# A change to a kernel

A Trainium2 kernel in raw Bass. Each change is traced through the code before it is run; then its result is given, and at the end why.

## The inputs

From the reference program:

~~~python
kernel_name = 'mk_adaln_ffn_d1_seqx_r2_9d275b'
~~~

The reference program's inputs, by name, type and shape:

~~~text
x: float32 [16, 512, 512]
fside_16xSxS_0: float32 [16, 512, 512]
cond_64: float32 [16, 64]
mask_BxS_bk0: bool [16, 512]
L0_cond_g_in: float32 [512]
L0_cond_null_attn_bias: float32 [16]
L0_cond_Wq: float32 [512, 1024]
L0_cond_Wkv: float32 [512, 128]
L0_cond_Wo: float32 [1024, 512]
L0_cond_g_out: float32 [512]
L0_ffn_norm_weight: float32 [512]
L0_ffn_router_weight: float32 [16, 512]
L0_ffn_router_bias: float32 [16]
L0_ffn_fc1_weight: float32 [16, 2048, 512]
L0_ffn_fc1_bias: float32 [16, 2048]
L0_ffn_fc2_weight: float32 [16, 512, 2048]
L0_ffn_fc2_bias: float32 [16, 512]
~~~

## The kernel

This version passes the check below. Parts that the changes do not touch are left out, as marked.

~~~python
from contextlib import ExitStack
import concourse.bass as bass
import concourse.mybir as mybir
from concourse.alu_op_type import AluOpType as ALU
F32 = mybir.dt.float32
F32R = mybir.dt.float32r
BF16 = mybir.dt.bfloat16
I32 = mybir.dt.int32
U32 = mybir.dt.uint32
U8 = mybir.dt.uint8
I16 = mybir.dt.int16
U16 = mybir.dt.uint16
# ... lines 13 to 37 left out
CLEARED = 54
ATTEND_SIGNALS = {
    "k_in": 1, "q_in": 1, "xn_out": 1, "bias_in": 4, "weight_out": 1, "weight_in": 1, "k_half": 1, "k_stats": 1,
    "k_rooted": 1, "k_root": 1, "k_scale": 1, "k_normed": 1, "q_half": 1, "q_stats": 1, "q_rooted": 1, "q_root": 1,
    "q_scale": 1, "q_normed": 1, "o_half": 1, "o_stats": 1, "o_rooted": 1, "o_root": 1, "o_scale": 1,
    "y_normed": 1, "kx_turned": 1, "kx_hi_done": 1, "kx_done": 1, "qx_turned": 1, "qx_hi_done": 1, "qx_done": 1,
    "kv_ready": 1, "kv_kept": 1, "k_turned": 1, "kT_hi_done": 1, "kT_done": 1, "v_hi_done": 1, "v_done": 1,
    "q_ready": 2, "q_kept": 2, "q_turned": 2, "qT_hi_done": 2, "qT_done": 2, "null_ready": 1, "null_summed": 1,
    "max_begun": 1, "hide_ready": 1, "bias_ready": 4, "scored": 4, "biased": 4, "tile_max": 4, "max_found": 1,
# ... lines 47 to 70 left out
def make_lists(nc, ctx, io, keep):
    with ExitStack() as scope:
        def sb(name, shape, dt=F32):
            return scope.enter_context(nc.sbuf_tensor("lists_" + name, shape, dt))
        def sem(name):
            return ctx.enter_context(nc.semaphore("lists_" + name))
# ... lines 77 to 90 left out
        with nc.Block() as block:
            @block.sync
            def _(sp):
# ... lines 94 to 98 left out
                for group in keep["signals"].values():
# ... lines 100 to 123 left out
                pool.memset(keep["logits"][:, :, :], 0.0).then_inc(ident_done, 1)
                pool.wait_ge(ident_done, 6)
            @block.scalar
            def _(act):
                act.wait_ge(mask_in, 16)
                nc.scalar.activation(keep["hidden"][:, 0:NT, :], mask8[:, :].rearrange("p (t j) -> p t j", j=P),
                                     ACT.Copy, bias=MASKED, scale=-MASKED).then_inc(hidden_done, 1)
                act.wait_ge(gain_in, 16)
                act.wait_ge(raw_in[0], 16)
                for k in range(KD):
                    nc.scalar.activation(keep["wkv_hi"][:, k, :], keep["wkv_raw"][:, k, :], ACT.Copy, scale=g_col[:, k:k + 1])\
                        .then_inc(keep["hi_done"], 1)
                act.wait_ge(raw_in[1], 32)
                for k in range(KD // 2):
                    nc.scalar.activation(keep["wq_hi"][:, k, :], keep["wq_raw"][0][:, k, :], ACT.Copy, scale=g_col[:, k:k + 1])\
                        .then_inc(keep["hi_done"], 1)
                act.wait_ge(hidden_done, 1)
                act.wait_ge(keep["hi_done"], KD + KD // 2)
            @block.vector
            def _(dve):
                step = Count(dve, keep["setup_step"])
                step.inc(nc.vector.memset(zero[:, :], 0.0))
                step.step(nc.vector.memset(tri[:, :, :], 1.0))
                for q in range(QT - 1):
                    step.inc(nc.vector.memset(tri[:, q, q + 1:QT], 0.0))
                has = keep["has_key"]
                seen4 = seen[:, :].rearrange("p (b q) -> p b q", q=QT)
                has4 = has[:, :].rearrange("p (b q) -> p b q", q=QT)
                dve.wait_ge(mask_in, 16)
                words = mask8[:, :].bitcast(I32).rearrange("p (t j) -> p t j", j=P // 4)
                step.step(nc.vector.tensor_reduce(has[:, :], words, AX_X, ALU.max))
                step.step(nc.vector.tensor_scalar(has[:, :], has[:, :], 0.0, None, ALU.is_gt))
                step.step(nc.vector.tensor_copy(seen4[:, :, 0], has4[:, :, 0]))
                for q in range(1, QT):
                    step.step(nc.vector.tensor_tensor(seen4[:, :, q], seen4[:, :, q - 1], has4[:, :, q], ALU.max))
                pair5 = seen_pair.rearrange("p (b q) k -> p b q k", q=QT)
                for q in range(QT):
                    step.step(nc.vector.tensor_tensor(pair5[:, :, q, :], has4,
                                                      tri[:, q, :].unsqueeze(1).to_broadcast([P, B, QT]), ALU.mult))
                step.inc(nc.vector.tensor_scalar(keep["unseen"][:, :], seen[:, :], -1.0, 1.0, ALU.mult, ALU.add))
                step.step(nc.vector.tensor_tensor_scan(rank_k, pairs, zero[:, :], 0.0, ALU.add, ALU.add))
                ranks = rank_k.rearrange("p (t k) -> p t k", k=QT)
                step.step(nc.vector.tensor_reduce(begin[:, :], seen_pair, AX_X, ALU.add))
                step.step(nc.vector.tensor_tensor(begin[:, :], ranks[:, :, QT - 1], begin[:, :], ALU.subtract))
                step.step(nc.vector.tensor_tensor(carry.rearrange("p (t k) -> p t k", k=QT), ranks,
                                                  spread(begin[:, :], [P, NT, QT]), ALU.subtract))
                step.step(nc.vector.tensor_scalar(carry, carry, 1.0, None, ALU.is_gt))
                dve.wait_ge(iotas_done, 4)
                dve.wait_ge(slots_done, 1)
                step.step(nc.vector.tensor_scalar(diag, diag, 0.0, None, ALU.is_equal))
                name_pairs(nc, step, keep, 0, slot[:, 0:1], hit_k[:, :])
                step.step(nc.vector.tensor_scalar(keep["kl_f"][:, 0, 7:8], rank_k[:, NT * QT - 1:NT * QT], 1.0 - DEPTH, 1.0,
                                                  ALU.add, ALU.max))
                step.step(nc.vector.tensor_copy(keep["kl_i"][:, 0, :], keep["kl_f"][:, 0, :]))
                step.inc(nc.vector.tensor_copy(keep["hit"][:, 0:1], slot[:, 1:2]))
                step.inc(nc.vector.memset(keep["hidden"][:, NT, :], MASKED))
                step.wait()
                keep["steps"] = step.n
def name_pairs(nc, step, keep, a, slot, hit_k):
    kl, hit = keep["kl_f"], keep["hit"]
    step.step(nc.vector.scalar_tensor_tensor(hit_k, keep["rank_k"], slot, keep["pairs"], ALU.is_equal, ALU.mult))
    for c, column in ((0, "key_tile"), (2, "bias_tile"), (3, "off_diag"), (4, "query_tile"), (6, "carry")):
        step.step(nc.vector.scalar_tensor_tensor(keep["junk"], hit_k, 1.0, keep[column], ALU.mult, ALU.mult,
                                                 accum_out=kl[:, a, c:c + 1]))
    step.step(nc.vector.memset(kl[:, a, 7:8], 0.0))
    step.step(nc.vector.tensor_reduce(hit[:, 1:2], hit_k, AX_X, ALU.max))
    step.step(nc.vector.tensor_scalar(hit[:, 1:2], hit[:, 1:2], -float(NONE), float(NONE), ALU.mult, ALU.add))
    for c in (0, 4):
        step.step(nc.vector.tensor_tensor(kl[:, a, c + 1:c + 2], hit[:, 1:2], kl[:, a, c:c + 1], ALU.add))
def fill(engine, keep, piece):
    rows = N // PIECES
    engine.dma_start(keep["xn_dram"][piece * rows:(piece + 1) * rows, :].rearrange("(p n) d -> p (n d)", p=P),
                     f32(keep["wq_hi"][:, 0:KD // 2, :]).rearrange("p k n -> p (k n)")).then_inc(keep["xn_filled"], 16)
def matmul3(nc, out, left, right, first, last):
    (lh, ll), (rh, rl) = left, right
    nc.tensor.matmul(out, lh, rh, start=first, stop=False)
    nc.tensor.matmul(out, lh, rl, start=False, stop=False)
    return nc.tensor.matmul(out, ll, rh, start=False, stop=last)
def attend(nc, ctx, io, keep):
    with ExitStack() as scope:
# ... lines 204 to 210 stand in the diff
            return signals[name]
        def flat(ap):
            return ap.rearrange("p a b -> p (a b)")
        k_x, q_x = sb("k_x", [P, D]), sb("q_x", [P, D])
        k_n, q_n = sb("k_n", [P, D]), sb("q_n", [P, D])
        kx_hi, kx_lo = sb("kx_hi", [P, KD, P], F32R), sb("kx_lo", [P, KD, P], F32R)
        qx_hi, qx_lo = sb("qx_hi", [P, KD, P], F32R), sb("qx_lo", [P, KD, P], F32R)
        kkv = sb("kkv", [P, 3 * DH])
        kT_hi, kT_lo = sb("kT_hi", [P, 2, P], F32R), sb("kT_lo", [P, 2, P], F32R)
        v_hi, v_lo = sb("v_hi", [P, 3 * DH], F32R), sb("v_lo", [P, 3 * DH], F32R)
        q = sb("q", [P, H, DH])
        q_null = sb("q_null", [P, H, DH])
        null_dot = sb("null_dot", [P, H])
        qT_hi, qT_lo = sb("qT_hi", [P, KO, P], F32R), sb("qT_lo", [P, KO, P], F32R)
        bias, sc, spread_w = keep["bias"], keep["sc"], keep["spread_w"]
        hide = sb("hide", [P, P])
        pT_hi, pT_lo = sb("pT_hi", [P, H, P], F32R), sb("pT_lo", [P, H, P], F32R)
        neg_max = sb("neg_max", [P, 2, H])
        neg_new, neg_tile = sb("neg_new", [P, H]), sb("neg_tile", [P, H])
        drop, alpha = sb("drop", [P, H]), sb("alpha", [P, H])
        sums, total, kept_sum = sb("sums", [P, H]), sb("total", [P, 2, H]), sb("kept_sum", [P, H])
        weight = sb("weight", [P, 2, 2, KO])
        weight_T = sb("weight_T", [4 * KO, P])
        null_col = sb("null_col", [P, 1])
        state = sb("state", [P, 2, KO, P])
        oT_hi, oT_lo = sb("oT_hi", [P, KO, P], F32R), sb("oT_lo", [P, KO, P], F32R)
        y, xn = keep["rows"][:, 0, :], keep["rows"][:, 1, :]
        y_sq = sb("y_sq", [P, D], BF16)
        xnT = sb("xnT", [P, KD, P])
        k_st, k_mv, k_r, k_b = sb("k_st", [P, 6]), sb("k_mv", [P, 2]), sb("k_r", [P, 1]), sb("k_b", [P, 1])
        q_st, q_mv, q_r, q_b = sb("q_st", [P, 6]), sb("q_mv", [P, 2]), sb("q_r", [P, 1]), sb("q_b", [P, 1])
        o_st, o_mv, o_r, o_b = sb("o_st", [P, 6]), sb("o_mv", [P, 2]), sb("o_r", [P, 1]), sb("o_b", [P, 1])
        y_ms, y_r = sb("y_ms", [P, 1]), sb("y_r", [P, 1])
        bank = [scope.enter_context(nc.psum_tensor(f"attend_bank{n}", [P, 512], F32)) for n in range(8)]
        b_qx, b_kx, b_kv, b_kT = bank[5], bank[4], bank[0], bank[0]
        b_q, b_qT = (bank[6], bank[5]), (bank[6], bank[3])
        b_s = bank[0], bank[0], bank[7], bank[5]
        b_pT = bank[7], bank[2], bank[1], bank[3]
        b_pv = bank[2], bank[6]
        b_o, b_w, b_xnT, b_lg = bank[4], bank[5], bank[7], bank[1]
        k_in, q_in, xn_out = sem("k_in"), sem("q_in"), sem("xn_out")
        bias_in = sems("bias_in", 4)
        weight_out, weight_in = sem("weight_out"), sem("weight_in")
        k_half, k_stats, k_rooted, k_root, k_scale, k_normed = (
            sem(n) for n in ("k_half", "k_stats", "k_rooted", "k_root", "k_scale", "k_normed"))
        q_half, q_stats, q_rooted, q_root, q_scale, q_normed = (
            sem(n) for n in ("q_half", "q_stats", "q_rooted", "q_root", "q_scale", "q_normed"))
        o_half, o_stats, o_rooted, o_root, o_scale, y_normed = (
            sem(n) for n in ("o_half", "o_stats", "o_rooted", "o_root", "o_scale", "y_normed"))
        kx_turned, kx_hi_done, kx_done = sem("kx_turned"), sem("kx_hi_done"), sem("kx_done")
        qx_turned, qx_hi_done, qx_done = sem("qx_turned"), sem("qx_hi_done"), sem("qx_done")
        kv_ready, kv_kept, k_turned, kT_hi_done, kT_done, v_hi_done, v_done = (
            sem(n) for n in ("kv_ready", "kv_kept", "k_turned", "kT_hi_done", "kT_done", "v_hi_done", "v_done"))
        q_ready, q_kept, q_turned, qT_hi_done, qT_done = (
            sems(n, 2) for n in ("q_ready", "q_kept", "q_turned", "qT_hi_done", "qT_done"))
        null_ready, null_summed, max_begun = sem("null_ready"), sem("null_summed"), sem("max_begun")
        hide_ready = sem("hide_ready")
        bias_ready, scored, biased, tile_max = (
            sems(n, 4) for n in ("bias_ready", "scored", "biased", "tile_max"))
        max_found, max_ready, max_kept, alpha_ready = (
            sem(n) for n in ("max_found", "max_ready", "max_kept", "alpha_ready"))
        probs_ready, pT_turned, pT_hi_done, pT_done = (
            sems(n, 4) for n in ("probs_ready", "pT_turned", "pT_hi_done", "pT_done"))
        sum_kept, sum_ready, inv_ready, weight_ready, weight_turned, weight_copied = (
            sem(n) for n in ("sum_kept", "sum_ready", "inv_ready", "weight_ready", "weight_turned", "weight_copied"))
        pv_ready, pv_scaled, old_scaled, o_ready, oT_hi_done, oT_done = (
            sems(n, 2) for n in ("pv_ready", "pv_scaled", "old_scaled", "o_ready", "oT_hi_done", "oT_done"))
        proj_ready, y_ready, y_squared, y_rooted, y_root = (
            sem(n) for n in ("proj_ready", "y_ready", "y_squared", "y_rooted", "y_root"))
        xn_ready, xn_turned, xnT_copied, logit_ready, logits_kept = (
            sem(n) for n in ("xn_ready", "xn_turned", "xnT_copied", "logit_ready", "logits_kept"))
        wo_in, wo_hi_done, wo_done = sem("wo_in"), sem("wo_hi_done"), sem("wo_done")
        elsewhere = sem("elsewhere")
        null_in, begun, passed = sem("null_in"), sem("begun"), sem("passed")
        lists_out, kl_in = sem("lists_out"), sem("kl_in")
        CONSTANTS = 9
        ident, half = keep["ident"], keep["half"]
        wo_raw = spread_w[:, :, :, :].rearrange("p w g q -> p (w g q)").rearrange("p (k d) -> p k d", d=D)
        def half_wo(a):
            return slice(a * KO // 2, (a + 1) * KO // 2)
# ... lines 291 to 320 left out
        with nc.Block() as block:
            @block.sync
            def _(sp):
# ... lines 324 to 328 left out
                    at = number(sp, n, 4, NT - 1)
                    free(sp, q_normed, n)
                    sp.dma_start(q_x[:, :], io["x"][bass.ds(at * P, P), :]).then_inc(q_in, 16)
                def load_bias(n, c):
                    at = number(sp, n, 2, QT * QT - 1)
                    free(sp, biased[c], n)
                    sp.dma_start(bias[:, c * GH:(c + 1) * GH, :],
                                 io["bias"][bass.ds(at * P, P), c * GH * P:(c + 1) * GH * P]
                                 .rearrange("p (h j) -> p h j", h=GH)).then_inc(bias_in[c], 16)
                def weights_out(n):
                    sp.wait_ge(weight_in, n * 32 + 1)
                    alone(sp, passed)
                    done(sp, weight_copied, n)
                    alone(sp, passed)
                    sp.dma_start(keep["weight_dram"], weight_T[:, :]).then_inc(weight_out, 16)
                def load_wo(a):
                    if a == 1:
                        sp.wait_ge(wo_done, 2)
                    sp.dma_start(wo_raw, io["wo"][:, half_wo(a), :]).then_inc(wo_in, 16)
                def weights_in(n, last):
                    to = weights_of(last)
                    if isinstance(n, int) and n == 0:
                        sp.wait_ge(wo_done, 3)
                    sp.wait_ge(weight_out, n * 16 + 17)
                    alone(sp, passed)
                    if last:
                        for c in range(NG):
                            done(sp, biased[c], n)
                            alone(sp, passed)
                    else:
                        free(sp, o_ready[0], n)
                        alone(sp, passed)
                        free(sp, o_ready[1], n)
                    for t in range(2):
                        sp.dma_start(to[t * DH:(t + 1) * DH, :, :, :].rearrange("p w g q -> p (w g q)"),
                                     keep["weight_dram"][t * 2 * KO:(t + 1) * 2 * KO, :]
                                     .rearrange("(o r) q -> o (r q)", o=1).to_broadcast([DH, 2 * KO * P]))\
                            .then_inc(weight_in, 16)
                def store(n):
                    at = number(sp, n, 5, NT)
                    done(sp, xn_ready, n)
                    sp.wait_ge(keep["xn_filled"], 16 * PIECES)
                    sp.dma_start(keep["xn_dram"][bass.ds(at * P, P), :], xn).then_inc(xn_out, 16)
                def load_constants():
                    sp.dma_start(keep["null_k"][:, :], io["null_k"].to_broadcast([P, DH])).then_inc(keep["const_in"], 16)
                    for name in ("g_out", "norm_w"):
                        sp.dma_start(keep[name][:, :], io[name].to_broadcast([P, D])).then_inc(keep["const_in"], 16)
                    sp.dma_start(keep["null_bias"][:, :], io["null_bias"].to_broadcast([P, H])).then_inc(keep["const_in"], 16)
                    sp.dma_start(keep["router_b"][:, :], io["router_b"].to_broadcast([P, E])).then_inc(keep["const_in"], 16)
                    sp.dma_start(keep["router_wT"][:, :, :], io["router_wT"]).then_inc(keep["const_in"], 16)
                def share_list():
                    sp.wait_ge(keep["lists_done"], 1)
                    sp.dma_start(keep["kl_dram"].rearrange("(a p) c -> p a c", p=P), keep["kl_i"][:, :, :]).then_inc(lists_out, 16)
                    sp.wait_ge(lists_out, 17)
                    sp.dma_start(keep["kl"][:, :], keep["kl_dram"].rearrange("(o p) c -> o (p c)", o=1)).then_inc(kl_in, 16)
                def turn(j, on, upto, edge):
                    if edge and on(0) and j == 2:
                        sp.wait_ge(keep["lo_done"], 2 * KD)
                    if on(-2):
                        load_bias(j - 2, 0)
                    if on(0):
                        load_query(j)
                    if on(-4):
                        weights_in(j - 4, is_last(edge, on, -4))
                    if on(0):
                        load_key(j)
                    if edge and on(0) and j == 0:
                        sp.dma_start(null_col[:, :], io["null_v"]).then_inc(null_in, 16)
                        load_constants()
                        share_list()
                    if edge and on(0) and j < 2:
                        load_wo(j)
                    if on(-2):
                        load_bias(j - 2, 3)
                    if on(-7):
                        store(j - 7)
                    if on(-2):
                        load_bias(j - 2, 2)
                    if on(-2):
                        load_bias(j - 2, 1)
# ... lines 409 to 414 stand in the diff
            def _(pool):
                def root(n, variance, scale, out, ready, steps, signal):
                    done(pool, ready, n)
                    alone(pool, passed)
                    nc.gpsimd.tensor_scalar(out, variance, scale, EPS, ALU.mult, ALU.add).then_inc(steps, 1)
                    done(pool, steps, n)
                    nc.gpsimd.tensor_tensor(out, out, half[:, :], ALU.pow).then_inc(signal, 1)
                def shift(n, out, mean, r, ready, signal):
                    done(pool, ready, n)
                    alone(pool, passed)
                    nc.gpsimd.tensor_scalar(out, mean, r, -1.0, ALU.mult, ALU.mult).then_inc(signal, 1)
                def key_root(n):
                    free(pool, k_normed, n)
                    root(n, k_mv[:, 1:2], 1.0, k_r[:, :], k_stats, k_rooted, k_root)
                    shift(n, k_b[:, :], k_mv[:, 0:1], k_r[:, :], k_root, k_scale)
                def query_root(n):
                    free(pool, q_normed, n)
                    root(n, q_mv[:, 1:2], 1.0, q_r[:, :], q_stats, q_rooted, q_root)
                    shift(n, q_b[:, :], q_mv[:, 0:1], q_r[:, :], q_root, q_scale)
                def out_root(n):
                    free(pool, y_normed, n)
                    root(n, o_mv[:, 1:2], 1.0, o_r[:, :], o_stats, o_rooted, o_root)
                    shift(n, o_b[:, :], o_mv[:, 0:1], o_r[:, :], o_root, o_scale)
                def rms_root(n):
                    free(pool, xn_ready, n)
                    root(n, y_ms[:, :], 1.0 / D, y_r[:, :], y_squared, y_rooted, y_root)
                def gain(n):
                    done(pool, y_normed, n)
                    nc.gpsimd.tensor_tensor(y, y, keep["g_out"][:, :], ALU.mult).then_inc(y_ready, 1)
                def mask_tile(n):
                    kt = number(pool, n, 1, NT)
                    dg = number(pool, n, 3, 1)
                    for c in range(NG):
                        free(pool, bias_ready[c], n)
                    nc.gpsimd.tensor_tensor(hide[:, :], flat(keep["hidden"][:, bass.ds(kt, 1), :]),
                                            flat(keep["causal"][:, bass.ds(dg, 1), :]), ALU.add).then_inc(hide_ready, 1)
                def mask_bias(n, c):
                    g = slice(c * GH, (c + 1) * GH)
                    pool.wait_ge(bias_in[c], n * 16 + 17)
                    done(pool, hide_ready, n)
                    nc.gpsimd.tensor_tensor(bias[:, g, :], bias[:, g, :],
                                            hide[:, :].unsqueeze(1).to_broadcast([P, GH, P]),
                                            ALU.add).then_inc(bias_ready[c], 1)
                def null_products(n):
                    done(pool, q_kept[0], n)
                    done(pool, q_kept[1], n)
                    free(pool, null_summed, n)
                    nc.gpsimd.tensor_tensor(q_null[:, :, :], q[:, :, :],
                                            keep["null_k"][:, :].unsqueeze(1).to_broadcast([P, H, DH]),
                                            ALU.mult).then_inc(null_ready, 1)
                def scale_old(n, b):
                    g = slice(b * 4, (b + 1) * 4)
                    carry = number(pool, n, 6, 1)
                    pool.wait_ge(weight_in, n * 32 + 33)
                    free(pool, o_ready[b], n)
                    nc.gpsimd.tensor_tensor(spread_w[:, 0, g, :],
                                            state[:, bass.ds(carry, 1), g, :].rearrange("p o g t -> p (o g) t"),
                                            spread_w[:, 0, g, :], ALU.mult).then_inc(old_scaled[b], 1)
                def add_new(n, b):
                    g = slice(b * 4, (b + 1) * 4)
                    done(pool, old_scaled[b], n)
                    done(pool, pv_scaled[b], n)
                    free(pool, oT_done[b], n)
                    nc.gpsimd.tensor_tensor(state[:, 1, g, :], spread_w[:, 0, g, :], spread_w[:, 1, g, :],
                                            ALU.add).then_inc(o_ready[b], 1)
                def new_sums(n, carry):
                    done(pool, alpha_ready, n)
                    free(pool, weight_ready, n)
                    free(pool, sum_ready, n)
                    nc.gpsimd.tensor_tensor(kept_sum[:, :], alpha[:, :], flat(total[:, bass.ds(carry, 1), :]), ALU.mult)\
                        .then_inc(sum_kept, 1)
                    for c in range(NG):
                        done(pool, probs_ready[c], n)
                    free(pool, inv_ready, n)
                    done(pool, sum_kept, n)
                    nc.gpsimd.tensor_tensor(total[:, 1, :], kept_sum[:, :], sums[:, :], ALU.add).then_inc(sum_ready, 1)
                def new_weight(n):
                    new = weight[:, :, :, :].rearrange("p t w g -> p w g t")
                    done(pool, inv_ready, n)
                    free(pool, weight_turned, n)
# ... lines 495 to 550 left out
            def _(act):
# ... lines 552 to 606 left out
                def weights(n):
                    act.wait_ge(weight_out, n * 16 + 1)
# ... lines 609 to 613 left out
                def out_norm(n, source):
                    free(act, xn_ready, n)
                    normed(n, y, source[:, :], o_r[:, :], o_b[:, :], o_scale, y_normed)
# ... lines 617 to 695 left out
            def _(dve):
# ... lines 697 to 712 left out
                def out_stats(n, source):
                    done(dve, proj_ready, n)
                    free(dve, o_scale, n)
                    stats(n, source[:, :], o_st, o_mv, o_half, o_stats)
# ... lines 717 to 738 left out
                def add_bias(n, c):
# ... lines 740 to 743 left out
                    nc.vector.scalar_tensor_tensor(flat(sc[:, g, :]), b_s[c][:, :], SCALE, flat(bias[:, g, :]),
                                                   ALU.mult, ALU.add).then_inc(biased[c], 1)
                def highest(n, c):
                    g = slice(c * GH, (c + 1) * GH)
                    done(dve, biased[c], n)
# ... lines 749 to 774 left out
                def scale_new(n, b, last):
                    g = slice(b * 4, (b + 1) * 4)
                    scaled = flat(weights_of(last)[:, 1, g, :])
                    dve.wait_ge(weight_in, n * 32 + 33)
# ... lines 779 to 790 left out
                def last_gain(n):
                    done(dve, y_normed, n)
# ... lines 793 to 796 left out
                def out_rows(n):
                    done(dve, y_root, n)
                    free(dve, xn_turned, n)
                    dve.wait_ge(xn_out, n * 16 + 1)
# ... lines 801 to 923 left out
            def _(pe):
# ... lines 925 to 1002 left out
                def turn(j, on, upto, edge):
                    if on(-2):
                        if edge:
                            pe.wait_ge(biased[0], upto(-3))
                            pe.wait_ge(biased[1], upto(-3))
# ... lines 1008 to 1010 left out
                    if on(-2):
                        if edge:
                            pe.wait_ge(biased[3], upto(-3))
# ... lines 1014 to 1022 left out
                    if on(-2):
                        if edge:
                            pe.wait_ge(biased[2], upto(-3))
# ... lines 1026 to 1028 left out
                    if on(-2):
                        if edge:
                            pe.wait_ge(biased[1], upto(-3))
                            pe.wait_ge(kv_kept, upto(-2))
                            pe.wait_ge(kT_done, upto(-2))
                        pe.wait_ge(biased[0], upto(-2))
                        scores(j - 2, 1)
                    if on(0):
# ... lines 1037 to 1040 left out
                        pe.wait_ge(biased[3], upto(-2))
# ... lines 1042 to 1052 left out
                    if on(-5) and not is_last(edge, on, -3):
                        if edge and not is_last(edge, on, -5):
                            pe.wait_ge(y_normed, upto(-7) if is_last(edge, on, -4) else upto(-6))
# ... lines 1056 to 1064 left out
                    if on(-1):
                        if edge:
                            pe.wait_ge(kv_kept, upto(-2))
                            pe.wait_ge(kT_done, upto(-2))
                            pe.wait_ge(biased[0], upto(-2))
                        pe.wait_ge(biased[1], upto(-2))
# ... lines 1071 to 1082 left out
                    if on(0):
                        if edge:
                            pe.wait_ge(q_kept[1], upto(-1))
                            pe.wait_ge(weight_copied, upto(-3))
                            pe.wait_ge(biased[3], upto(-2))
                        pe.wait_ge(qx_done, upto(0))
                        queries(j, 1)
                    if on(-6):
# ... lines 1091 to 1093 left out
                        pe.wait_ge(biased[2], upto(-2))
# ... lines 1095 to 1102 left out
                    if on(0):
                        if edge:
                            pe.wait_ge(kx_done, upto(-1))
                        pe.wait_ge(y_normed, upto(-5))
# ... lines 1107 to 1112 left out
                    if is_last(edge, on, -2):
                        pe.wait_ge(biased[0], upto(-2))
                        pe.wait_ge(biased[1], upto(-2))
# ... lines 1116 to 1121 left out
                    if on(-1):
                        if edge:
                            pe.wait_ge(kT_done, upto(-2))
                            pe.wait_ge(biased[0], upto(-2))
                            pe.wait_ge(biased[1], upto(-2))
                        pe.wait_ge(kv_kept, upto(-1))
                        keys_turned(j - 1)
                    if on(-2):
                        if edge:
                            pe.wait_ge(pT_done[0], upto(-3))
                            pe.wait_ge(biased[2], upto(-2))
# ... lines 1133 to 1140 left out
                    if on(-2):
                        if edge:
                            pe.wait_ge(weight_copied, upto(-3))
                            pe.wait_ge(biased[3], upto(-2))
# ... lines 1145 to 1150 left out
        with nc.Block() as block:
            @block.sync
            def _(sp):
                for s in cleared[0::5]:
                    sp.sem_clear(s)
            @block.gpsimd
            def _(pool):
                for s in cleared[1::5]:
                    pool.sem_clear(s)
            @block.scalar
            def _(act):
                for s in cleared[2::5]:
                    act.sem_clear(s)
            @block.vector
            def _(dve):
                for s in cleared[3::5]:
                    dve.sem_clear(s)
            @block.tensor
            def _(pe):
                for s in cleared[4::5]:
                    pe.sem_clear(s)
def route_and_experts(nc, ctx, io, keep):
# ... lines 1173 to 1189 left out
    with ExitStack() as scope:
        scope.enter_context(nc.allow_low_precision(reason="counts are whole numbers up to 1024"))
        def sb(name, shape, dt=F32):
            return scope.enter_context(nc.sbuf_tensor("experts_" + name, shape, dt))
        def sem(name):
            return ctx.enter_context(nc.semaphore("experts_" + name))
        def bank(name):
            return scope.enter_context(nc.psum_tensor("experts_" + name, [P, 512], F32))
# ... lines 1198 to 1271 left out
        same_i, same, before = p1_copy[:, 0:P].bitcast(I32), p1_copy[:, P:2 * P], p5_copy[:, 0:P]
# ... lines 1273 to 2220 left out
def program(nc, io):
    ctx = ExitStack()
    with ctx:
        def sb(name, shape, dt=F32):
            return ctx.enter_context(nc.sbuf_tensor(name, shape, dt))
        keep = {
# ... lines 2227 to 2229 left out
            "xn_filled": ctx.enter_context(nc.semaphore("xn_filled")),
# ... lines 2231 to 2235 left out
        with ExitStack() as scope:
            def sa(name, shape, dt=F32):
                return scope.enter_context(nc.sbuf_tensor(name, shape, dt))
            keep |= {
# ... lines 2240 to 2254 left out
                "hi_done": scope.enter_context(nc.semaphore("hi_done")),
                "lo_done": scope.enter_context(nc.semaphore("lo_done")),
                "lists_done": scope.enter_context(nc.semaphore("lists_done")),
                "const_in": scope.enter_context(nc.semaphore("const_in")),
                "consts_ready": scope.enter_context(nc.semaphore("consts_ready")),
                "setup_step": scope.enter_context(nc.semaphore("setup_step")),
                "raw_in": [scope.enter_context(nc.semaphore(n)) for n in ("wkv_in", "wq_in")],
# ... lines 2262 to 2269 left out
            keep["signals"] = {}
            for at, (name, n) in enumerate(ATTEND_SIGNALS.items()):
                holder = scope if at < CLEARED else ctx
                keep["signals"][name] = [holder.enter_context(nc.semaphore(f"attend_{name}{k}")) for k in range(n)]
# ... lines 2274 to 2316 left out
~~~

## The check

Each version is built for the chip and then run in the instruction-level simulator with its race detector on. The run must end, and the outputs must be finite and agree with the reference within bounds. A version can fail by a data race, a semaphore race, a deadlock, NaN or inf, wrong values, a read of memory that it has not written, or a refusal by the build. The simulator fills memory that was never written with NaN and refuses most reads of bytes that still belong to an earlier tile.

## Change 1, to the kernel above

~~~diff
--- before.py
+++ after.py
@@ -204,7 +204,9 @@
         def sb(name, shape, dt=F32):
             return scope.enter_context(nc.sbuf_tensor("attend_" + name, shape, dt))
         signals = keep["signals"]
-        cleared = [s for name in list(ATTEND_SIGNALS)[:CLEARED] for s in signals[name]]
+        late = ("xn_out", "weight_out", "weight_in", "o_half", "o_stats", "o_rooted", "o_root", "o_scale", "y_normed")
+        cleared = [s for name in late for s in signals[name]]
+        cleared_ahead = [s for name in list(ATTEND_SIGNALS)[:CLEARED] if name not in late for s in signals[name]]
         def sem(name):
             return signals[name][0]
         def sems(name, n):
@@ -409,6 +411,8 @@
                     if on(-3):
                         weights_out(j - 3)
                 turns(sp, turn)
+                for s in cleared_ahead:
+                    sp.sem_clear(s)
                 sp.wait_ge(xn_out, (full_turns(sp) + DEPTH) * 16 + 1)
                 alone(sp, passed)
             @block.gpsimd
~~~

### Trace

1. Hunk 1 splits `cleared`. It now holds only `late`: `xn_out`, `weight_out`, `weight_in`, five `o_*` signals and `y_normed`, nine semaphores. `cleared_ahead` holds every other signal of the first 54 names. Hunk 2 makes SP run `sp.sem_clear(s)` over `cleared_ahead` after `turns(sp, turn)` and before the final `xn_out` wait, inside the attention block. No buffer, bank or shape changes.

2. Which names are in `cleared_ahead`? Counting the printed rows: 8, then 16, 23, 30, 37 and 44. The next row holds `max_begun` 45, `hide_ready` 46, `bias_ready` 47, `scored` 48, `biased` 49, `tile_max` 50, `max_found` 51. So `biased[0]` to `biased[3]` are cleared early. Names 52 to 54 stand in left-out lines.

3. Is each semaphore still cleared exactly once? `late` goes to the five-engine block after attention, and the rest goes to SP. `cleared[0::5]` to `cleared[4::5]` cover nine entries. Each `late` name is among the first 24, so no name beyond 54 becomes cleared. The partition is complete.

4. What does SP know when it starts clearing? Let L be the last tile. Its last `store(j - 7)` runs at turn j = L+7 and contains `done(sp, xn_ready, n)` with n = L. After it comes only the issue of the `xn_dram` transfer. Previously the clears stood in a later `nc.Block()`, after every engine had left the attention block. Now SP holds only what `xn_ready(L)` implies.

5. SP's own waits: `free(sp, biased[c], n)`, `free(sp, q_normed, n)` and `done(sp, biased[c], n)` stand earlier on the same queue. The input loads `k_in`, `q_in` and `bias_in` were consumed to compute tile L, so their increments landed long before. These close by the data chain into `xn_ready(L)`.

6. Pool: `key_root`, `query_root`, `mask_bias` and `null_products` for L feed tile L. `rms_root(L)` gives `y_root`, and DVE `out_rows` starts with `done(dve, y_root, n)`. Pool's printed waits on the early names lie upstream of that chain, so nothing printed there is exposed.

7. DVE: `out_rows(L)` produces the rows behind `xn_ready(L)`. Its `highest` waits on `biased` belong to earlier stages. The tail afterwards keeps the logits; those names are not visibly in the cleared set, and the exact lines are left out.

8. PE: tile L's projection comes before `y_normed(L)` and hence before `xn_ready(L)`. But turning xn for the router comes after `xn_ready(L)`: it reads `xn`, writes `b_xnT = bank[7]`, and signals `xn_turned`. That PE work is not upstream of SP's last wait. Which waits stand in it?

9. `bank[7]` is also `b_s[2]`, whose reader is DVE's `scalar_tensor_tensor` that increments `biased[2]`. The PE turn shows `if on(-6):`, three left-out lines, then `pe.wait_ge(biased[2], upto(-2))` at the indentation of that block's body. It fits the guard for bank 7 before the xn transpose of tile j-6. The three hidden lines could start another branch, so the attribution is likely but not proven.

10. Run the end by hand. At j = L+6, `on(-6)` holds. PE executes `wait_ge(biased[2], total)` in the item that takes xn for L. SP at L+7 passes on `xn_ready(L)` and clears `biased[2]`. Neither depends on the other. Even if the `biased[2]` wait precedes PE's xn wait, `xn_ready(L)` needs only earlier items of PE, its projection among them. Nothing orders the PE wait before the clear.

11. Consequence: if the clear lands first, PE sees 0 and hangs. SP clears dozens of semaphores before the 49th name, so PE would usually pass first, yet order by timing is no order. The detector needs only a clear unordered with a wait. Does SP's `alone(sp, passed)` or its `xn_out` wait help? Both stand after the added clears, so neither does.

12. `y_normed` also has late PE waits such as `upto(-5)`, but it sits in `late` behind the block end, which closes it. `biased` has the same kind of tail wait and did not get that treatment.

13. Weighing: space and operands are untouched, and no data access moved. The fault met first is SP's clear of `biased[2]` without order against PE's tail wait. A hang is possible only on some schedules, while the unordered clear exists on all. Forecast: a semaphore race, with residual doubt from the hidden lines around `on(-6)`.

Verdict before the run: it fails with a semaphore race (chance of passing: 21 in 100).

### Result

The version failed with a semaphore race.

~~~text
SemaphoreRace: SP (I-1668) clears semaphore 173:attend_biased2 from 18 to 0 and is not ordered after PE (I-7414)'s wait for it >= 18, which this update can make false again: on hardware the wait may pass before that, after it, or never.
~~~

## Trying a fix

Steps 9 to 12 found this fault. Semaphore 173:attend_biased2 is `biased[2]`: SP's added `sem_clear` (I-1668) takes it from 18 to 0, unordered after PE's wait for 18 (I-7414), likely the bank 7 guard under `on(-6)`. The clear must follow PE's end of block.

~~~diff
--- before.py
+++ after.py
@@ -205,5 +205,6 @@
             return scope.enter_context(nc.sbuf_tensor("attend_" + name, shape, dt))
         signals = keep["signals"]
-        late = ("xn_out", "weight_out", "weight_in", "o_half", "o_stats", "o_rooted", "o_root", "o_scale", "y_normed")
+        late = ("xn_out", "weight_out", "weight_in", "o_half", "o_stats", "o_rooted", "o_root", "o_scale", "y_normed",
+                "biased")
         cleared = [s for name in late for s in signals[name]]
         cleared_ahead = [s for name in list(ATTEND_SIGNALS)[:CLEARED] if name not in late for s in signals[name]]
~~~

With `biased` in `late`, its four semaphores are cleared after every engine has left the attention block, so PE's tail wait comes first. The late list grows from 9 to 13 entries and each is still cleared once. The other early names appear to be used upstream of the last `xn_ready`. The risk is another tail wait in left-out lines, on `tile_max`, `max_found` or names 52 to 54, which SP clears after `biased[2]`. Chance of passing: 82 in 100.

The patched version passed the check.

The run confirms that the late clears cure the reported fault; the patched version was not run on a chip. It gives up four early clears, though the message names only `biased[2]`. "The clear must follow PE's end of block" is too strong: a signal from PE after its wait would also do. It is `cleared` that grows "from 9 to 13"; `late` has ten names. The `on(-6)` attribution rests on left-out lines, and the pass does not prove it.

## Why change 1 failed

The rule comes from the message: a clear that can make a wait false again must be ordered after that wait. Before the change, the end of the attention block gave that order, because the clears stood in the separate `nc.Block()` after it.

A chip could be harmed. The code has no order, and the message says the wait may pass "before that, after it, or never"; if it never passes, PE hangs. No run shows how often the order goes wrong. The Trainium skill's overview says engines run in parallel and synchronise only through semaphores.

The trace in hindsight. Steps 9 to 11 decided it. Step 12 is false in "`y_normed` also has late PE waits such as `upto(-5)`": that wait stands under `if on(0):`, whose last trip is the last tile's first turn, and the other printed PE wait on `y_normed` stands under `if on(-5)`. Neither is in the `on(-6)` tail, so "the same kind of tail wait" is not shown by the printed lines either. Step 4 is loose in "After it comes only the issue": `sp.wait_ge(keep["xn_filled"], 16 * PIECES)` stands between, but every `store` waits for that same value, so it adds nothing for L. Step 9 attributed the wait across three left-out lines, and step 7 left DVE's hidden tail open. The message confirms semaphore and engine, though not the line. The patched version's pass shows that the checker finds no further such race among the names still cleared early.

To carry over. When a semaphore clear moves ahead of a block's end, list every engine's last wait on that semaphore, including bank-reuse guards that are already satisfied, and check that something puts the clear after each of them: queue order on one engine, a block's end, or a chain of signals that starts after the wait and that the clearing engine waits for before it clears.
